# A change to a kernel

A Trainium2 kernel in raw Bass. Each change is traced through the code before it is run; then its result is given, and at the end why.

## The inputs

The reference program's inputs, by name, type and shape:

~~~text
x: float32 [32, 128, 128]
ctx_1024: float32 [32, 77, 128]
g_xattn: float32 [1]
g_ffn: float32 [1]
L0_xattn_w_q: float32 [128, 128]
L0_xattn_w_k: float32 [128, 128]
L0_xattn_w_v: float32 [128, 128]
L0_xattn_w_o: float32 [128, 128]
L0_ffn_sW1: float32 [1, 128, 512]
L0_ffn_sb1: float32 [1, 512]
L0_ffn_sW2: float32 [1, 512, 128]
L0_ffn_sb2: float32 [1, 128]
L0_ffn_rW1: float32 [15, 128, 256]
L0_ffn_rb1: float32 [15, 256]
L0_ffn_rW2: float32 [15, 256, 128]
L0_ffn_rb2: float32 [15, 128]
L0_ffn_gW: float32 [128, 15]
L0_ffn_gb: float32 [15]
~~~

## The kernel

This version passes the check below. Parts that the changes do not touch are left out, as marked.

~~~python
import math
from contextlib import ExitStack
import concourse.bass as bass
from concourse import mybir
P = 128
F32 = mybir.dt.float32
F32R = mybir.dt.float32r
ALU = mybir.AluOpType
ACT = mybir.ActivationFunctionType
AX = mybir.AxisListType
EPS = 1e-5
def flamingo_kernel(nc, x, ctxT, g_xattn, g_ffn, wqT, wkT, wvT, woT, w_chunks, b1_cols, b2_rows,
                    gW, gb, ident, head_of_row, gate_rows, rev_idx, out):
    B, S, D = x.shape
    KP = ctxT.shape[1] // B
    KV = KP - 1
    H, DK = 16, 8
    HQ = P // DK // 4
    GB = 4
    NG = B // GB
    GT = GB * S
    E = gW.shape[1]
    NCH = w_chunks.shape[2]
    CR, CS = 2, 4
    AHEAD = 3
    ROUTE = 25
    assert NCH == CS + E * CR
    SCALE = float(DK) ** -0.5
    BODY = 2 * GB
    LEAD = 3
    HG = H // HQ
    KS = 3 * HQ * DK
    HH = H // 2
    VB = HH * (P + DK) + P // 2
    NF = 4
    PIECES = ((0, None, None), (1, None, 2), (None, None, None), (3, None, None))
    PARTS = (((0, 1), (), (2, 3)), ((), (), (4,)), ((5, 6), (7,), ()), ((), (), ()))
    GR = HQ * DK
    with ExitStack() as ctx:
        def sb(name, shape, dt=F32):
            return ctx.enter_context(nc.sbuf_tensor(name, shape, dt))
        def sem(name):
            return ctx.enter_context(nc.semaphore(name))
# ... lines 44 to 51 left out
        gb_bc = sb("gb_bc", [P, E])
        ident_sb = sb("ident_sb", [P, P])
        head_mask = sb("head_mask", [P, HQ])
        gate_pick = sb("gate_pick", [P, E + 1])
# ... lines 56 to 66 left out
        xnT = sb("xnT", [P, GT])
        q_stack = sb("q_stack", [P, 2, HG, GT], F32R)
        k_stack = sb("k_stack", [P, HG, GB * KP])
        k_heads = sb("k_heads", [P, 2, HG, HQ, GB * KP], F32R)
        max_cols = sb("max_cols", [P, 2, HG, KS + HQ], F32R)
        ident_r = sb("ident_r", [P, P], F32R)
        v_all = sb("v_all", [P, 2, GT])
        v_den = sb("v_den", [P, 2, 2, VB])
# ... lines 75 to 85 left out
        top, total, inverse, place = (sb(n, [P, GB]) for n in ("top", "total", "inverse", "place"))
        gated_g = sb("gated_g", [P, 2, GB, E + 1])
        gatesT = sb("gatesT", [P, 2, GT], F32R)
        lgT = xnT[0:E, :]
        w_hi = k_heads[:].rearrange("p u g h k -> p (u g h k)")[:, 0:2 * NCH * P].rearrange("p (m c f) -> p m c f", m=2, c=NCH)
# ... lines 91 to 99 left out
        psum = ctx.enter_context(nc.psum_tensor("psum", [P, 8, 512], F32))
# ... lines 101 to 106 left out
        passed = sem("passed")
        w_in = sem("w_in")
        x_in = sem("x_in")
        moe_in = sem("moe_in")
        zeroed = sem("zeroed")
        fill_zeroed = sem("fill_zeroed")
        tanh_done = sem("tanh_done")
# ... lines 114 to 120 left out
        v_den_ready = sem("v_den_ready")
        id_ready = sem("id_ready")
        s_done = sem("s_done")
        max_done = sem("max_done")
# ... lines 125 to 148 left out
        b2_split = sem("b2_split")
        gates_fill = sem("gates_fill")
        x2T_done = sem("x2T_done")
        x2_hi_ready = sem("x2_hi_ready")
# ... lines 153 to 169 left out
        def walk(eng, slot):
            for o in range(LEAD):
                slot(0, o)
            with eng.Fori(0, NG // 2 - 1) as i:
                for o in range(LEAD, LEAD + BODY):
                    slot(i, o)
            for o in range(LEAD, LEAD + BODY):
                slot(NG // 2 - 1, o)
        def front_bank(g, j):
            return psum[:, 5 + j % 3, :] if isinstance(g, int) and g == 0 else f_ps
        def prep_bank(i, o, bank):
            return 5 if isinstance(i, int) and i * 2 + o == 0 else bank
        def below(i, o, limit):
            return not isinstance(i, int) or i * BODY + o < limit
        def walk_groups(eng, group):
            group(0, 0)
            with eng.Fori(0, NG // 2 - 1) as i:
                for o in (1, 2):
                    group(i, o)
            group(NG // 2 - 1, 1)
        @block.sync
        def _(sp):
            def load_group(i, u):
                g = i * 2 + u
                sp.wait_ge(x_in, g * 32)
                sp.sem_inc(passed, 1)
                if not isinstance(i, int) or i > 0:
                    sp.wait_ge(front_out, (i * 2 + (u - 1)) * NF)
                    sp.sem_inc(passed, 1)
                sp.dma_start(x_all[:, bass.ds(g * GB, GB), :],
                             x[bass.ds(g * GB, GB), :, :].rearrange("b t d -> t b d")).then_inc(x_in, 16)
                sp.dma_start(ctx_buf[:, u, :], ctxT[:, bass.ds(g * (GB * KP), GB * KP)]).then_inc(x_in, 16)
            load_group(0, 0)
            for dst, src in ((w_kT, wkT), (ident_sb, ident), (w_qT, wqT), (w_vT, wvT), (head_mask, head_of_row), (w_oT, woT)):
                sp.dma_start(dst[:], src).then_inc(w_in, 16)
            load_group(0, 1)
            sp.wait_ge(fill_zeroed, 2)
            for dst, src in ((gates[:, 0:1], g_xattn.rearrange("(a b) -> a b", a=1).partition_broadcast(P)),
                             (gates[:, 1:2], g_ffn.rearrange("(a b) -> a b", a=1).partition_broadcast(P)),
                             (gb_bc[:], gb.rearrange("(a e) -> a e", a=1).partition_broadcast(P)),
                             (rev_sb[:], rev_idx), (gw_sb[:], gW), (gate_pick[:], gate_rows),
                             (b2[0:E + 1, :], b2_rows), (b2[32:32 + E + 1, :], b2_rows), (b1c[:], b1_cols)):
                sp.dma_start(dst, src).then_inc(moe_in, 16)
            with sp.Fori(1, NG // 2) as i:
                for u in range(2):
                    load_group(i, u)
            sp.wait_ge(k_heads_ready, NG)
            sp.wait_ge(v_den_ready, B)
            def load_weights(i, r):
                p = i * 4 + r
                if not isinstance(i, int) or i > 0:
                    sp.wait_ge(w_split, (i * 4 + (r - 3)) * 2)
                    sp.sem_inc(passed, 1)
                sp.dma_start(w_raw[r], w_chunks[:, :, bass.ds(p * 2, 2), :]).then_inc(w_raw_in[r], 16)
            for r in range(4):
                load_weights(0, r)
            with sp.Fori(1, NCH // 8) as i:
                for r in range(4):
                    load_weights(i, r)
            load_weights(NCH // 8, 0)
            def group(i, o):
                j = i * 2 + o
                sp.wait_ge(y_ready, j + 1)
                sp.sem_inc(passed, 1)
                sp.dma_start(out[bass.ds(j * GB, GB), :, :].rearrange("b t d -> t b d"),
                             out_buf[:, o % 2, :].rearrange("p (b d) -> p b d", b=GB)).then_inc(y_out, 16)
                sp.wait_ge(y_out, (j + 1) * 16)
                sp.sem_inc(out_free, 1)
            sp.sem_inc(out_free, 2)
            walk_groups(sp, group)
        @block.gpsimd
        def _(pool):
            pool.memset(half_pow[:], -0.5)
            pool.memset(euler[:], math.e)
            pool.memset(max_cols[:].bitcast(F32), 0.0)
            pool.memset(probs[:], 0.0)
            pool.memset(k_stack[:], -1.0).then_inc(zeroed, 1)
            def rstd(g):
                pool.wait_ge(ln1_var, g + 1)
                nc.gpsimd.tensor_tensor(rstd1[:], var1[:], half_pow[:, 0:GB], ALU.pow).then_inc(ln1_rstd, 1)
            def expand_k(g, u):
                pool.wait_ge(front_out, g * NF + 1)
                pool.sem_inc(passed, 1)
                for hh in range(HQ):
                    ins = nc.gpsimd.tensor_scalar(k_heads[:, u, :, hh, :], k_stack[:], head_mask[:, hh:hh + 1], 1.0, ALU.mult, ALU.mult)
                ins.then_inc(k_heads_ready, 1)
            def place_v(i, o):
                n = i * BODY + o
                u, b = o // GB % 2, o % GB
                pool.wait_ge(front_out, (i * 2 + (o // GB + 1)) * NF)
                pool.sem_inc(passed, 1)
                if o >= 2:
                    pool.wait_ge(av_done, n * 2 - 2)
                    pool.sem_inc(passed, 1)
                for p in range(2):
                    dst = v_den[0:KV, o % 2, p, p * 64:p * 64 + HH * (P + DK)].rearrange("k (h c) -> k h c", h=HH)[:, :, 0:DK]
                    src = v_all[0:KV, u, b * P + p * 64:b * P + p * 64 + 64].rearrange("k (h c) -> k h c", h=HH)
                    ins = nc.gpsimd.tensor_copy(dst, src)
                ins.then_inc(v_den_ready, 1)
            pool.wait_ge(zeroed, 1)
            rstd(0)
            pool.memset(v_den[:], 0.0).then_inc(zeroed, 1)
            pool.wait_ge(zeroed, 2)
            for r in range(2):
                for p in range(2):
                    ones = v_den[:, r, p, (1 - p) * 64:(1 - p) * 64 + HH * (P + DK)].rearrange("k (h c) -> k h c", h=HH)[:, :, 0:DK]
                    ins = pool.memset(ones, 1.0)
            ins.then_inc(zeroed, 1)
            pool.wait_ge(zeroed, 3)
            pool.wait_ge(w_in, 6 * 16)
            expand_k(0, 0)
            rstd(1)
            def slot(i, o):
                if below(i, o, B):
                    place_v(i, o)
                if o % GB == 1 and below(i, o, B - GB):
                    expand_k(i * 2 + o // GB + 1, (o // GB + 1) % 2)
                if o % GB == 3 and below(i, o, B - 2 * GB):
                    rstd(i * 2 + o // GB + 2)
            walk(pool, slot)
            def rstd2_of(k, cols):
                pool.wait_ge(ln2_var, k + 1)
                nc.gpsimd.tensor_tensor(rstd2[:, cols], var2[:, cols], half_pow[:, cols], ALU.pow).then_inc(ln2_rstd, 1)
            rstd2_of(0, slice(0, GB))
            pool.wait_ge(st_done, B * HG)
            for p in range(NCH // 2):
                if p == 4:
                    rstd2_of(1, slice(GB, B - GB))
                    rstd2_of(2, slice(B - GB, B))
                chunks = slice(p * 2, p * 2 + 2)
                pool.wait_ge(w_raw_in[p % 4], (p // 4 + 1) * 16)
                nc.gpsimd.tensor_scalar(w_hi[:, :, chunks, :], w_raw[p % 4], 1.0, 1.0, ALU.mult, ALU.mult).then_inc(w_split, 1)
                pool.wait_ge(w_split, p * 2 + 1)
                nc.gpsimd.tensor_tensor(w_lo[:, :, chunks, :], w_raw[p % 4], w_hi[:, :, chunks, :].bitcast(F32), ALU.subtract).then_inc(w_split, 1)
            def group(i, o):
                j = i * 2 + o
                if not isinstance(j, int) or j < NG - 1:
                    pool.wait_ge(route_step, (j + 1) * ROUTE + 3)
                    pool.sem_inc(passed, 1)
                    nc.gpsimd.tensor_tensor(weights[:], euler[:], logits[:], ALU.pow).then_inc(soft_exp, 1)
            walk_groups(pool, group)
        @block.scalar
        def _(act):
            def leading(i, gi, unit):
                g = i * 2 + gi
                u = gi % 2
                j, hg = unit // HG * 2, unit % HG
                src = front_bank(g, j)[hg * GR:(hg + 1) * GR]
                if hg == 0:
                    act.wait_ge(front_done, g * NF + (j + 1))
                for r in (1, 0) if j == 0 else (2, 0):
                    if j == 0:
                        ins = nc.scalar.activation(k_stack[r * GR:(r + 1) * GR, hg, :].bitcast(F32R), src[:, 0:GB * KP], ACT.Copy)
                    else:
                        ins = nc.scalar.activation(q_stack[r * GR:(r + 1) * GR, u, hg, :], src, ACT.Copy)
                ins.then_inc(front_hi, 1)
            def denominators(i, o):
                n = i * BODY + o
                act.wait_ge(av_done, n * 2 + 2)
                if o >= 1:
                    act.wait_ge(rden_done, n)
                lower, upper = o_ps[o % 2]
                nc.scalar.activation(den[0:64, :], lower[64:128, :], ACT.Copy)
                nc.scalar.activation(den[64:128, :], upper[0:64, :], ACT.Copy).then_inc(den_out, 1)
            act.wait_ge(zeroed, 1)
            for unit in range(2 * HG):
                leading(0, 0, unit)
            act.wait_ge(moe_in, 9 * 16)
            nc.scalar.activation(tanh_g[:], gates[:], ACT.Tanh).then_inc(tanh_done, 1)
            act.wait_ge(fill_zeroed, 2)
            def max_rows(i, o):
                u, b = o // GB % 2, o % GB
                act.wait_ge(mT_done, i * BODY + (o + 1))
                nc.scalar.activation(q_stack[KS:KS + HQ, u, :, b * S:(b + 1) * S],
                                     m_ps[KS:KS + HQ, :].rearrange("r (g s) -> r g s", g=HG), ACT.Copy).then_inc(m_ready, 1)
            def x2_leading(i, o):
                act.wait_ge(x2T_done, i * 2 + (o + 1))
                nc.scalar.activation(x2_hi[:, o % 2, :], psum[:, prep_bank(i, o, 6), :], ACT.Copy).then_inc(x2_hi_ready, 1)
            def exps(i, o, g):
                n = i * BODY + o
                act.wait_ge(st_done, n * 4 + (g + 1))
                if g == 0 and o >= 2:
                    act.wait_ge(av_done, n * 2 - 2)
                nc.scalar.activation(probs[0:KV, o % 2, g * 512:(g + 1) * 512], st_ps[g % 2][0:KV, :],
                                     ACT.Exp, scale=SCALE).then_inc(exp_done, 1)
            def slot(i, o):
                parts = PARTS[o % GB] if below(i, o, B - GB) else ((), (), ())
                if o >= 2 and below(i, o, B + 2):
                    denominators(i, o - 2)
                if below(i, o, B):
                    exps(i, o, 0)
                    exps(i, o, 1)
                for unit in parts[0]:
                    leading(i, o // GB + 1, unit)
                if below(i, o, B):
                    exps(i, o, 2)
                    exps(i, o, 3)
                for unit in parts[1]:
                    leading(i, o // GB + 1, unit)
                if below(i, o + 1, B):
                    max_rows(i, o + 1)
                for unit in parts[2]:
                    leading(i, o // GB + 1, unit)
                if not below(i, o, B + 1):
                    if i * BODY + o == B + 1:
                        x2_leading(0, 0)
            max_rows(0, 0)
            walk(act, slot)
            def logits_turned_out(i, o):
                act.wait_ge(lgT_done, i * 2 + (o + 1))
                nc.scalar.activation(lgT, psum[0:E, prep_bank(i, o, 7), :], ACT.Copy).then_inc(lgT_out, 1)
            def exp_logits(i, o):
                act.wait_ge(route_step, (i * 2 + o) * ROUTE + 3)
                nc.scalar.activation(weights[:], logits[:], ACT.Exp).then_inc(soft_exp, 1)
            def gelu(i, o, c):
                m = (i * 2 + o) * NCH + c
                act.wait_ge(l1_done, m + 1)
                if c < CS:
                    dst = hid_gated[(2 * o + c) % 4]
                    if isinstance(m, int) and m < 4:
                        act.wait_ge(av_done, B * 2)
                    else:
                        act.wait_ge(h_lo_ready, m - 3)
                else:
                    dst = hid[:, c % 2, :]
                    before = (i * 2 + o) * (NCH - CS) + (c - CS - 1)
                    if not isinstance(before, int) or before > 0:
                        act.wait_ge(h_gated, before)
                nc.scalar.activation(dst, psum[:, c % 2, :], ACT.Gelu, bias=b1c[:, c:c + 1]).then_inc(gelu_done, 1)
            def leading_h(i, o, c):
                m = (i * 2 + o) * NCH + c
                if c < CS:
                    act.wait_ge(gelu_done, m + 1)
                else:
                    act.wait_ge(h_gated, (i * 2 + o) * (NCH - CS) + (c - CS + 1))
                if not isinstance(m, int) or m >= 4:
                    act.wait_ge(l2_done, m - 3)
                nc.scalar.activation(h_hi[:, (2 * o + c) % 4, :], hid_gated[(2 * o + c) % 4], ACT.Copy).then_inc(h_hi_ready, 1)
            def gate_leading(i, o):
                act.wait_ge(gT_done, i * 2 + (o + 1))
                nc.scalar.activation(gatesT[0:E + 1, o % 2, :], psum[0:E + 1, prep_bank(i, o, 7), :], ACT.Copy).then_inc(gT_hi, 1)
            def group(i, o):
                last = isinstance(i, int) and i * 2 + o == NG - 1
                for c in range(NCH):
                    if c + 1 < NCH:
                        gelu(i, o, c + 1)
                    elif not last:
                        gelu(i, o + 1, 0)
                    leading_h(i, o, c)
                    if not last:
                        if c == 3:
                            x2_leading(i, o + 1)
                        if c == 7:
                            logits_turned_out(i, o + 1)
                        if c == 31:
                            gate_leading(i, o + 1)
                    if isinstance(i, int) and i * 2 + o == 0 and c == 2:
                        gate_leading(0, 0)
            logits_turned_out(0, 0)
            exp_logits(0, 0)
            gelu(0, 0, 0)
            walk_groups(act, group)
        @block.vector
        def _(dve):
            def front_copy(i, gi, j):
                g = i * 2 + gi
                ps = front_bank(g, j)
                dve.wait_ge(front_done, g * NF + (j + 1))
                if j == 1:
                    nc.vector.tensor_copy(xnT[:], ps).then_inc(front_out, 1)
                else:
                    nc.vector.tensor_copy(v_all[0:KV, gi % 2, :], ps[0:KV, :]).then_inc(front_out, 1)
            def trailing(i, gi, unit):
                g = i * 2 + gi
                u = gi % 2
                j, hg = unit // HG * 2, unit % HG
                src = front_bank(g, j)[hg * GR:(hg + 1) * GR]
                dve.wait_ge(front_hi, g * (2 * HG) + (unit + 1))
                if j == 0:
                    ins = nc.vector.tensor_tensor(k_stack[2 * GR:3 * GR, hg, :].bitcast(F32R), src[:, 0:GB * KP],
                                                  k_stack[0:GR, hg, :], ALU.subtract)
                else:
                    ins = nc.vector.tensor_tensor(q_stack[GR:2 * GR, u, hg, :], src,
                                                  q_stack[0:GR, u, hg, :].bitcast(F32), ALU.subtract)
                if hg == HG - 1:
                    ins.then_inc(front_out, 1)
            def ln1_stats(i, gi):
                g = i * 2 + gi
                dve.wait_ge(x_in, (g + 1) * 32)
                dve.sem_inc(passed, 1)
                for b in range(GB):
                    ins = nc.vector.bn_stats(stats[:, b, :], x_all[:, bass.ds(g * GB + b, 1), :].rearrange("p a d -> p (a d)"))
                ins.then_inc(stats1_done, 1)
                dve.wait_ge(stats1_done, g + 1)
                dve.sem_inc(passed, 1)
                for b in range(GB):
                    ins = nc.vector.bn_aggr(mv1[:, b, :], stats[:, b, :])
                ins.then_inc(mv1_done, 1)
                dve.wait_ge(mv1_done, g + 1)
                nc.vector.tensor_scalar(var1[:], mv1[:, :, 1:2].rearrange("p b a -> p (b a)"), EPS, None, ALU.add).then_inc(ln1_var, 1)
            def ln1_apply(i, gi):
                g = i * 2 + gi
                dve.wait_ge(ln1_rstd, g + 1)
                for b in range(GB):
                    ins = nc.vector.tensor_scalar(xn[:, b, :], x_all[:, bass.ds(g * GB + b, 1), :].rearrange("p a d -> p (a d)"),
                                                  mv1[:, b, 0:1], rstd1[:, b:b + 1], ALU.subtract, ALU.mult)
                ins.then_inc(xn_ready, 1)
            nc.vector.memset(q_stack[KS:P, :, :, :].bitcast(F32), 0.0).then_inc(fill_zeroed, 1)
            ln1_stats(0, 0)
            dve.wait_ge(w_in, 6 * 16)
            nc.vector.tensor_copy(ident_r[:], ident_sb[:]).then_inc(id_ready, 1)
            ln1_apply(0, 0)
            nc.vector.memset(b2[:], 0.0).then_inc(fill_zeroed, 1)
            nc.vector.memset(gatesT[:].bitcast(F32), 0.0).then_inc(gates_fill, 1)
            nc.vector.memset(gated_g[:], 1.0).then_inc(gates_fill, 1)
            dve.wait_ge(zeroed, 2)
            for unit in range(HG):
                trailing(0, 0, unit)
            front_copy(0, 0, 1)
            for unit in range(HG, 2 * HG):
                trailing(0, 0, unit)
            front_copy(0, 0, 3)
            ln1_stats(0, 1)
            def maxima(i, o, g):
                n = i * BODY + o
                if o >= 2 and g == 0:
                    dve.wait_ge(mT_done, n - 1)
                dve.wait_ge(s_done, n * 4 + (g + 1))
                nc.vector.tensor_reduce(max_cols[:, o % 2, g, KS:KS + HQ],
                                        s_ps[g % 2][:, 0:HQ * KP].rearrange("q (h k) -> q h k", h=HQ), AX.X, ALU.max).then_inc(max_done, 1)
            def tile(n):
                return x_all[:, bass.ds(n, 1), :].rearrange("p a d -> p (a d)")
            def residual(i, o):
                n = i * BODY + o
                dve.wait_ge(wo_done, n + 1)
                nc.vector.scalar_tensor_tensor(tile(n), y_ps, tanh_g[:, 0:1], tile(n), ALU.mult, ALU.add).then_inc(x1_done, 1)
            def residual_stats(i, o):
                n = i * BODY + o
                dve.wait_ge(x1_done, n + 1)
                dve.sem_inc(passed, 1)
                nc.vector.bn_stats(stats2[:, bass.ds(n, 1), :].rearrange("p a d -> p (a d)"), tile(n)).then_inc(stats2_done, 1)
            def invert(i, o):
                dve.wait_ge(den_out, i * BODY + (o + 1))
                nc.vector.reciprocal(r_den[:], den[:]).then_inc(rden_done, 1)
            def normalise(i, o):
                n = i * BODY + o
                lower, upper = o_ps[o % 2]
                dve.wait_ge(rden_done, n + 1)
                if o >= 2:
                    dve.wait_ge(wo_done, n - 1)
                nc.vector.tensor_tensor(onT[0:64, o % 2, :], lower[0:64, :], r_den[0:64, :], ALU.mult)
                nc.vector.tensor_tensor(onT[64:128, o % 2, :], upper[64:128, :], r_den[64:128, :], ALU.mult).then_inc(on_ready, 1)
            for g in range(HG):
                maxima(0, 0, g)
            dve.wait_ge(tanh_done, 1)
            def split_small():
                dve.wait_ge(moe_in, 9 * 16)
                nc.vector.tensor_copy(gate_pick_r[:], gate_pick[:])
                nc.vector.tensor_copy(gw_parts[:, 0, :], gw_sb[:]).then_inc(b2_split, 1)
                nc.vector.tensor_copy(b2_parts[:, 0, :], b2[:]).then_inc(b2_split, 1)
                dve.wait_ge(b2_split, 2)
                nc.vector.tensor_tensor(gw_parts[:, 1, :], gw_sb[:], gw_parts[:, 0, :].bitcast(F32), ALU.subtract).then_inc(b2_split, 1)
                nc.vector.tensor_tensor(b2_parts[:, 1, :], b2[:], b2_parts[:, 0, :].bitcast(F32), ALU.subtract).then_inc(b2_split, 1)
            def ln2_stats(k, first, end):
                dve.wait_ge(stats2_done, end)
                for n in range(first, end):
                    ins = nc.vector.bn_aggr(mv2[:, n, :], stats2[:, n, :])
                ins.then_inc(mv2_done, 1)
                dve.wait_ge(mv2_done, k + 1)
                nc.vector.tensor_scalar(var2[:, first:end], mv2[:, first:end, 1:2].rearrange("p b a -> p (b a)"), EPS, None,
                                        ALU.add).then_inc(ln2_var, 1)
            def normalise_group(i, o):
                j = i * 2 + o
                if isinstance(j, int) and j < 2:
                    dve.wait_ge(ln2_rstd, 2 * j + 1)
                if not isinstance(j, int) or j > 0:
                    dve.wait_ge(x2T_done, j)
                    dve.sem_inc(passed, 1)
                for b in range(GB):
                    t = j * GB + b
                    ins = nc.vector.tensor_scalar(xn[:, b, :], x_all[:, bass.ds(t, 1), :].rearrange("p a d -> p (a d)"),
                                                  mv2[:, bass.ds(t, 1), 0:1].rearrange("p a d -> p (a d)"),
                                                  rstd2[:, bass.ds(t, 1)], ALU.subtract, ALU.mult)
                ins.then_inc(xn2_ready, 1)
            def x2_trailing(i, o):
                dve.wait_ge(x2_hi_ready, i * 2 + (o + 1))
                nc.vector.tensor_tensor(x2_lo[:, o % 2, :], psum[:, prep_bank(i, o, 6), :], x2_hi[:, o % 2, :].bitcast(F32), ALU.subtract).then_inc(x2_lo_ready, 1)
            def route(i, o, k):
                j = i * 2 + o
                if k > 0:
                    dve.wait_ge(route_step, j * ROUTE + k)
                    dve.sem_inc(passed, 1)
                r, part = divmod(k - 5, 6)
                def over_e(t):
                    return t[:].unsqueeze(2).broadcast_to([P, GB, E])
                if k == 0:
# ... lines 566 to 581 left out
                elif k == ROUTE - 1:
                    if not isinstance(j, int) or j >= 2:
                        dve.wait_ge(gT_done, j - 1)
                        dve.sem_inc(passed, 1)
                    ins = nc.vector.tensor_tensor(gated_g[:, o % 2, :, 0:E], pick[:], over_e(inverse), ALU.mult)
                elif part == 0:
                    ins = nc.vector.tensor_reduce(top[:], (left if r else weights)[:], AX.X, ALU.max)
# ... lines 589 to 599 left out
            def slot(i, o):
                coming = below(i, o, B - GB)
                parts = PARTS[o % GB] if coming else ((), (), ())
                ended = o >= 2 and below(i, o, B + 2)
                if below(i, o + 1, B):
                    maxima(i, o + 1, 0)
                    maxima(i, o + 1, 1)
                if o >= 3:
                    residual(i, o - 3)
                if ended:
                    invert(i, o - 2)
                if o >= 3:
                    residual_stats(i, o - 3)
                if ended:
                    normalise(i, o - 2)
                if below(i, o + 1, B):
                    maxima(i, o + 1, 2)
                    maxima(i, o + 1, 3)
                for unit in parts[0]:
                    trailing(i, o // GB + 1, unit)
                if coming and o % GB == 0:
                    ln1_apply(i, o // GB + 1)
                if coming and o % GB == 1:
                    front_copy(i, o // GB + 1, 1)
                for unit in parts[1] + parts[2]:
                    trailing(i, o // GB + 1, unit)
                if coming and o % GB == 3:
                    front_copy(i, o // GB + 1, 3)
                if o % GB == 3 and below(i, o, B - 2 * GB):
                    ln1_stats(i, o // GB + 2)
                if not below(i, o, B - 2):
                    first = i * BODY + o - (B - 2)
                    if first == 0:
                        split_small()
                        ln2_stats(0, 0, GB)
                    elif first == 1:
                        ln2_stats(1, GB, B - GB)
                        normalise_group(0, 0)
                    elif first == 3:
                        x2_trailing(0, 0)
                    elif first == 4:
                        ln2_stats(2, B - GB, B)
            walk(dve, slot)
            def gate_trailing(i, o):
                dve.wait_ge(gT_hi, i * 2 + (o + 1))
                nc.vector.tensor_tensor(gatesT[32:32 + E + 1, o % 2, :], psum[0:E + 1, prep_bank(i, o, 7), :],
                                        gatesT[0:E + 1, o % 2, :].bitcast(F32), ALU.subtract).then_inc(gT_lo, 1)
            def gate_hidden(i, o, c):
                j = i * 2 + o
                e = (c - CS) // CR
                dve.wait_ge(gelu_done, j * NCH + (c + 1))
                if (c - CS) % CR == 0:
                    dve.wait_ge(spread_done, j * E + (e + 1))
                dve.wait_ge(h_lo_ready, j * NCH + (c - 3))
                nc.vector.tensor_tensor(hid_gated[(2 * o + c) % 4], hid[:, c % 2, :], psum[:, 2 + e % 2, :], ALU.mult).then_inc(h_gated, 1)
            def trailing_h(i, o, c):
                m = (i * 2 + o) * NCH + c
                q = (2 * o + c) % 4
                dve.wait_ge(h_hi_ready, m + 1)
                if not isinstance(m, int) or m >= 4:
                    dve.wait_ge(l2_done, m - 3)
                nc.vector.tensor_tensor(h_lo[:, q, :], hid_gated[q], h_hi[:, q, :].bitcast(F32), ALU.subtract).then_inc(h_lo_ready, 1)
            def yT_leaves(i, o):
                j = i * 2 + o
                dve.wait_ge(l2_done, (j + 1) * NCH)
                if not isinstance(j, int) or j > 0:
                    dve.wait_ge(y_turned, j)
                nc.vector.tensor_copy(yT_sb, psum[:, 4 + o % 2, :]).then_inc(yT_out, 1)
            def result(i, o):
                j = i * 2 + o
                dve.wait_ge(y_turned, j + 1)
                dve.sem_inc(passed, 1)
                dve.wait_ge(out_free, j + 1)
                dve.sem_inc(passed, 1)
                nc.vector.scalar_tensor_tensor(out_buf[:, o % 2, :], psum[:, 6, :], tanh_g[:, 1:2],
                                               x_all[:, bass.ds(j * GB, GB), :].rearrange("p a d -> p (a d)"),
                                               ALU.mult, ALU.add).then_inc(y_ready, 1)
            def group(i, o):
# ... lines 678 to 708 left out
                if last:
                    yT_leaves(i, o)
                    result(i, o)
            dve.wait_ge(gates_fill, 2)
            for k in range(10):
                route(0, 0, k)
            walk_groups(dve, group)
        @block.tensor
        def _(pe):
            def front(i, gi, j):
                g = i * 2 + gi
                u = gi % 2
                ps = front_bank(g, j)
                if not isinstance(g, int) or g > 0:
                    pe.wait_ge(front_out, g * NF + j)
                elif j >= 3:
                    pe.wait_ge(front_out, j - 2)
                if j == 1:
                    pe.wait_ge(xn_ready, g + 1)
                    for b in range(GB):
                        ins = nc.tensor.transpose(ps[:, b * S:(b + 1) * S], xn[:, b, :], ident_sb[:])
                elif j == 0:
                    pe.wait_ge(x_in, (g + 1) * 32)
                    ins = nc.tensor.matmul(ps[:, 0:GB * KP], w_kT[:], ctx_buf[:, u, :], start=True, stop=True)
                elif j == 2:
                    pe.wait_ge(front_out, g * NF + 2)
                    ins = nc.tensor.matmul(ps, w_qT[:], xnT[:], start=True, stop=True)
                else:
                    for b in range(GB):
                        ins = nc.tensor.matmul(ps[0:KV, b * P:(b + 1) * P], ctx_buf[:, u, b * KP:b * KP + KV], w_vT[:],
                                               start=True, stop=True)
                ins.then_inc(front_done, 1)
            def scores(i, o, g):
                n = i * BODY + o
                u, b = o // GB % 2, o % GB
                if b == 0 and g == 0:
                    pe.wait_ge(k_heads_ready, i * 2 + (o // GB + 1))
                    pe.wait_ge(front_out, (i * 2 + o // GB) * NF + 3)
                if o >= 1 or g >= 2:
                    pe.wait_ge(max_done, n * 4 + (g - 1))
                rhs = k_heads[0:KS, u, g, :, b * KP:(b + 1) * KP]
                nc.tensor.matmul(s_ps[g % 2][:, 0:HQ * KP].rearrange("q (h k) -> q h k", h=HQ),
                                 q_stack[0:KS, u, g, b * S:(b + 1) * S], rhs, start=True, stop=True).then_inc(s_done, 1)
            def turn_max(i, o):
                n = i * BODY + o
                pe.wait_ge(max_done, n * 4 + 4)
                if o >= 4:
                    pe.wait_ge(x1_done, n - 3)
                for g in range(HG):
                    ins = nc.tensor.matmul(m_ps[0:KS + HQ, g * S:(g + 1) * S], max_cols[:, o % 2, g, :], ident_r[:],
                                           start=True, stop=True)
                ins.then_inc(mT_done, 1)
            def scores_t(i, o, g):
                n = i * BODY + o
                u, b = o // GB % 2, o % GB
                if g == 0:
                    pe.wait_ge(m_ready, n + 1)
                if o >= 1 or g >= 2:
                    pe.wait_ge(exp_done, n * 4 + (g - 1))
                for hh in range(HQ):
                    ins = nc.tensor.matmul(st_ps[g % 2][0:KV, hh * S:(hh + 1) * S], k_heads[:, u, g, hh, b * KP:b * KP + KV],
                                           q_stack[:, u, g, b * S:(b + 1) * S], start=True, stop=True)
                ins.then_inc(st_done, 1)
            def values(i, o, p, heads):
                n = i * BODY + o
                if p == 0 and heads[0] == 0:
                    pe.wait_ge(exp_done, n * 4 + 4)
                    pe.wait_ge(v_den_ready, n + 1)
                    if o >= 2:
                        pe.wait_ge(on_ready, n - 1)
                for h in heads:
                    ins = nc.tensor.matmul(o_ps[o % 2][p], v_den[:, o % 2, p, h * P:(h + 1) * P],
                                           probs[:, o % 2, (p * HH + h) * S:(p * HH + h + 1) * S],
                                           start=(h == 0), stop=(h == HH - 1))
                if heads[-1] == HH - 1:
                    ins.then_inc(av_done, 1)
            def project(i, o):
                n = i * BODY + o
                pe.wait_ge(on_ready, n + 1)
                if below(i, o + 3, B):
                    pe.wait_ge(m_ready, n + 4)
                else:
                    pe.wait_ge(x1_done, n)
                nc.tensor.matmul(y_ps, onT[:, o % 2, :], w_oT[:], start=True, stop=True).then_inc(wo_done, 1)
            pe.wait_ge(w_in, 6 * 16)
            pe.wait_ge(id_ready, 1)
            for j in range(NF):
                front(0, 0, j)
            for g in range(HG):
                scores(0, 0, g)
            def turn_x2(i, o):
                j = i * 2 + o
                pe.wait_ge(xn2_ready, j + 1)
                if not isinstance(j, int) or j >= 3:
                    pe.wait_ge(y_ready, j - 2)
                for b in range(GB):
                    ins = nc.tensor.transpose(psum[:, prep_bank(i, o, 6), b * S:(b + 1) * S], xn[:, b, :], ident_sb[:])
                ins.then_inc(x2T_done, 1)
            def slot(i, o):
                pieces = PIECES[o % GB] if below(i, o, B - GB) else (None, None, None)
                now, ahead, behind = below(i, o, B), below(i, o + 1, B), o >= 1 and below(i, o, B + 1)
                early, late = range(HH // 2), range(HH // 2, HH)
                if now:
                    scores_t(i, o, 0)
                    scores_t(i, o, 1)
                if ahead:
                    scores(i, o + 1, 0)
                    scores(i, o + 1, 1)
                if o >= 3:
                    project(i, o - 3)
                if behind:
                    values(i, o - 1, 0, early)
                if ahead:
                    scores(i, o + 1, 2)
                    scores(i, o + 1, 3)
                if pieces[0] is not None:
                    front(i, o // GB + 1, pieces[0])
                if behind:
                    values(i, o - 1, 0, late)
                if now:
                    scores_t(i, o, 2)
                    scores_t(i, o, 3)
                if pieces[1] is not None:
                    front(i, o // GB + 1, pieces[1])
                if behind:
                    values(i, o - 1, 1, early)
                if ahead:
                    turn_max(i, o + 1)
                if pieces[2] is not None:
                    front(i, o // GB + 1, pieces[2])
                if behind:
                    values(i, o - 1, 1, late)
                if not below(i, o, B) and i * BODY + o == B:
                    turn_x2(0, 0)
            turn_max(0, 0)
            walk(pe, slot)
            def logits_turned(i, o):
                j = i * 2 + o
                pe.wait_ge(x2_lo_ready, j + 1)
                if not isinstance(j, int) or j > 0:
                    pe.wait_ge(gT_lo, j)
                ps = psum[0:E, prep_bank(i, o, 7), :]
                nc.tensor.matmul(ps, gw_parts[:, 0, :], x2_hi[:, o % 2, :], start=True, stop=False)
                nc.tensor.matmul(ps, gw_parts[:, 0, :], x2_lo[:, o % 2, :], start=False, stop=False)
                nc.tensor.matmul(ps, gw_parts[:, 1, :], x2_hi[:, o % 2, :], start=False, stop=True).then_inc(lgT_done, 1)
            def turn_logits(i, o):
                pe.wait_ge(lgT_out, i * 2 + (o + 1))
                pe.sem_inc(passed, 1)
                for b in range(GB):
                    ins = nc.tensor.transpose(psum[:, prep_bank(i, o, 7), b * E:(b + 1) * E], lgT[:, b * S:(b + 1) * S], ident_sb[0:E, 0:E])
                ins.then_inc(lg_done, 1)
            def turn_gates(i, o):
                pe.wait_ge(route_step, (i * 2 + (o + 1)) * ROUTE)
                for b in range(GB):
                    ins = nc.tensor.transpose(psum[0:E + 1, prep_bank(i, o, 7), b * S:(b + 1) * S], gated_g[:, o % 2, b, :], ident_sb[:])
                ins.then_inc(gT_done, 1)
            def spread_gates(i, o, e):
                j = i * 2 + o
                if e == 0:
                    pe.wait_ge(gT_lo, j + 1)
                before = j * (NCH - CS) + (e - 1) * CR
                if not isinstance(before, int) or before > 0:
                    pe.wait_ge(h_gated, before)
                nc.tensor.matmul(psum[:, 2 + e % 2, :], gate_pick_r[:, e:e + 1].broadcast_to([P, P]), gatesT[:, o % 2, :],
                                 start=True, stop=True).then_inc(spread_done, 1)
            def layer1(i, o, c):
                j = i * 2 + o
                m = j * NCH + c
                if not isinstance(m, int) or m >= 2:
                    pe.wait_ge(gelu_done, m - 1)
                if isinstance(j, int) and j == 0 and c % 2 == 0:
                    pe.wait_ge(w_split, c + 2)
                ps = psum[:, c % 2, :]
                nc.tensor.matmul(ps, w_hi[:, 0, c, :], x2_hi[:, o % 2, :], start=True, stop=False)
                nc.tensor.matmul(ps, w_hi[:, 0, c, :], x2_lo[:, o % 2, :], start=False, stop=False)
                nc.tensor.matmul(ps, w_lo[:, 0, c, :], x2_hi[:, o % 2, :], start=False, stop=True).then_inc(l1_done, 1)
            def layer2(i, o, c):
                m = (i * 2 + o) * NCH + c
                q = (2 * o + c) % 4
                pe.wait_ge(h_hi_ready, m + 1)
                pe.wait_ge(h_lo_ready, m + 1)
                ps = psum[:, 4 + o % 2, :]
                nc.tensor.matmul(ps, w_hi[:, 1, c, :], h_hi[:, q, :], start=False, stop=False, skip_group_check=True)
                nc.tensor.matmul(ps, w_hi[:, 1, c, :], h_lo[:, q, :], start=False, stop=False, skip_group_check=True)
                nc.tensor.matmul(ps, w_lo[:, 1, c, :], h_hi[:, q, :], start=False, stop=c == NCH - 1, skip_group_check=True).then_inc(l2_done, 1)
            def start_yT(i, o):
                j = i * 2 + o
                if not isinstance(j, int) or j >= 2:
                    pe.wait_ge(yT_out, j - 1)
                for k, part in enumerate((x2_hi, x2_lo)):
                    nc.tensor.matmul(psum[:, 4 + o % 2, :], ident_r[:], part[:, o % 2, :], start=k == 0, stop=False, skip_group_check=True)
            def output_biases(i, o):
                pe.wait_ge(gT_lo, i * 2 + (o + 1))
                for part in range(2):
                    nc.tensor.matmul(psum[:, 4 + o % 2, :], b2_parts[:, part, :], gatesT[:, o % 2, :], start=False, stop=False, skip_group_check=True)
            def turn_yT(i, o):
                j = i * 2 + o
                pe.wait_ge(yT_out, j + 1)
                if not isinstance(j, int) or j < NG - 2:
                    pe.wait_ge(x2_lo_ready, j + 3)
                elif j == NG - 1:
                    pe.wait_ge(y_ready, j)
                for b in range(GB):
                    ins = nc.tensor.transpose(psum[:, 6, b * S:(b + 1) * S], yT_sb[:, b * S:(b + 1) * S], ident_sb[:])
                ins.then_inc(y_turned, 1)
            def group(i, o):
                first = isinstance(i, int) and i * 2 + o == 0
                last = isinstance(i, int) and i * 2 + o == NG - 1
                for c in range(NCH):
                    ahead = c + AHEAD
                    if ahead < NCH:
# ... lines 920 to 951 left out
_INS = ["x", "ctxT", "g_xattn", "g_ffn", "wqT", "wkT", "wvT", "woT", "w_chunks", "b1_cols", "b2",
        "gW", "gb", "ident", "head_of_row", "gate_rows", "rev_idx"]
def kernel(**inputs):
# ... lines 955 to 979 left out
    for name in _INS:
        a = np.ascontiguousarray(data[name])
        arrays[f"in_{name}"] = a
        args.append(nc.dram_tensor(f"in_{name}", a.shape, mybir.dt.from_np(a.dtype), kind="ExternalInput").ap())
    shape = data["x"].shape
    args.append(nc.dram_tensor("out_0", shape, F32, kind="ExternalOutput").ap())
# ... lines 986 to 989 left out
~~~

## The check

Each version is built for the chip and then run in the instruction-level simulator with its race detector on. The run must end, and the outputs must be finite and agree with the reference within bounds. A version can fail by a data race, a semaphore race, a deadlock, NaN or inf, wrong values, a read of memory that it has not written, or a refusal by the build. The simulator fills memory that was never written with NaN and refuses most reads of bytes that still belong to an earlier tile.

## Change 1, to the kernel above

~~~diff
--- before.py
+++ after.py
@@ -268,6 +268,8 @@
                 ins.then_inc(v_den_ready, 1)
             pool.wait_ge(zeroed, 1)
             rstd(0)
+            pool.wait_ge(w_in, 6 * 16)
+            expand_k(0, 0)
             pool.memset(v_den[:], 0.0).then_inc(zeroed, 1)
             pool.wait_ge(zeroed, 2)
             for r in range(2):
@@ -276,8 +278,6 @@
                     ins = pool.memset(ones, 1.0)
             ins.then_inc(zeroed, 1)
             pool.wait_ge(zeroed, 3)
-            pool.wait_ge(w_in, 6 * 16)
-            expand_k(0, 0)
             rstd(1)
             def slot(i, o):
                 if below(i, o, B):
@@ -331,6 +331,8 @@
                 lower, upper = o_ps[o % 2]
                 nc.scalar.activation(den[0:64, :], lower[64:128, :], ACT.Copy)
                 nc.scalar.activation(den[64:128, :], upper[0:64, :], ACT.Copy).then_inc(den_out, 1)
+            act.wait_ge(w_in, 6 * 16)
+            nc.scalar.activation(ident_r[:], ident_sb[:], ACT.Copy).then_inc(id_ready, 1)
             act.wait_ge(zeroed, 1)
             for unit in range(2 * HG):
                 leading(0, 0, unit)
@@ -476,16 +478,14 @@
                 ins.then_inc(xn_ready, 1)
             nc.vector.memset(q_stack[KS:P, :, :, :].bitcast(F32), 0.0).then_inc(fill_zeroed, 1)
             ln1_stats(0, 0)
-            dve.wait_ge(w_in, 6 * 16)
-            nc.vector.tensor_copy(ident_r[:], ident_sb[:]).then_inc(id_ready, 1)
             ln1_apply(0, 0)
             nc.vector.memset(b2[:], 0.0).then_inc(fill_zeroed, 1)
-            nc.vector.memset(gatesT[:].bitcast(F32), 0.0).then_inc(gates_fill, 1)
-            nc.vector.memset(gated_g[:], 1.0).then_inc(gates_fill, 1)
-            dve.wait_ge(zeroed, 2)
+            dve.wait_ge(zeroed, 1)
             for unit in range(HG):
                 trailing(0, 0, unit)
             front_copy(0, 0, 1)
+            nc.vector.memset(gatesT[:].bitcast(F32), 0.0).then_inc(gates_fill, 1)
+            nc.vector.memset(gated_g[:], 1.0).then_inc(gates_fill, 1)
             for unit in range(HG, 2 * HG):
                 trailing(0, 0, unit)
             front_copy(0, 0, 3)
@@ -791,7 +791,6 @@
                     pe.wait_ge(x1_done, n)
                 nc.tensor.matmul(y_ps, onT[:, o % 2, :], w_oT[:], start=True, stop=True).then_inc(wo_done, 1)
             pe.wait_ge(w_in, 6 * 16)
-            pe.wait_ge(id_ready, 1)
             for j in range(NF):
                 front(0, 0, j)
             for g in range(HG):
@@ -840,6 +839,7 @@
                     values(i, o - 1, 1, late)
                 if not below(i, o, B) and i * BODY + o == B:
                     turn_x2(0, 0)
+            pe.wait_ge(id_ready, 1)
             turn_max(0, 0)
             walk(pe, slot)
             def logits_turned(i, o):
~~~

### Trace

1. Hunks in order.
- Pool: `pool.wait_ge(w_in, 6 * 16)` and `expand_k(0, 0)` move ahead of the `v_den` zeroing. Touches `k_heads`, `k_stack`, `head_mask`, `front_out`, `k_heads_ready`.
- Pool: the old place of those two lines is emptied; `rstd(1)` follows `zeroed` 3 directly.
- Scalar: new `w_in` wait and a Copy from `ident_sb` to `ident_r`, with `id_ready` +1.
- Vector: its `w_in` wait and `ident_r` copy go; `zeroed` 2 becomes 1; the `gatesT` and `gated_g` fills move behind `front_copy(0, 0, 1)`.
- Tensor: the `id_ready` wait leaves the place before `front`.
- Tensor: it returns just before `turn_max(0, 0)`.

2. Constants: HQ = 128/8/4 = 4, HG = 4, GR = 32, KS = 96, NF = 4.

3. Does the early `expand_k(0, 0)` close a cycle? It waits for `front_out` 1, which comes from `trailing(0, 0, 3)`. Before that, Vector needs `x_in` 32, `ln1_rstd` 1, `zeroed` 1 and `front_hi` 1 to 4. Pool gives `zeroed` 1 with the `k_stack` memset and `ln1_rstd` 1 with `rstd(0)`, both ahead of the moved call. Scalar gives `front_hi` after `w_in` 96, `zeroed` 1 and `front_done` 1. Tensor gives `front_done` 1 after `w_in` 96 and `x_in` 32. With the old `zeroed` 2 on Vector there would be a cycle, since that increment now follows `expand_k`; the change to 1 removes it.

4. Does `expand_k` read complete bytes? `k_stack` rows 0-63 come from Scalar, rows 64-95 from Vector, rows 96-127 from the memset. `front_out` 1 follows the last trailing unit, and each unit waited for its `front_hi`. Pool itself passed `zeroed` 1 for the memset, and `head_mask` is covered by the moved `w_in` wait. The four writes precede `ins.then_inc(k_heads_ready, 1)`; nothing reads `k_heads` sooner.

5. Which of Vector's accesses leaned on `zeroed` 2? The second increment stands for `v_den` only, and Vector's printed lines name no `v_den`. Its write of `k_stack[64:96]` needs the `k_stack` memset, which is `zeroed` 1. `max_cols` was filled before `k_stack`; each Q7 core starts an instruction after its own share of the one before, as the Trainium skill's GPSIMD page says, so the completed third memset covers it. The first `maxima` also waits for `s_done`, behind `k_heads_ready` 1.

6. Can scores running before the `v_den` zeroing expose it? `values` waits `v_den_ready` n + 1. `place_v` is issued by Pool after `zeroed` 3, so both the zeros and the ones have landed. No printed line lets `k_heads_ready` stand for `v_den`.

7. The new Scalar Copy: fp32 SBUF in, F32R SBUF out, 128 partitions, legal for the engine; `leading` already produces F32R by the same function. `ident_sb` is one of the six DMAs, and only the full 96 passes. `id_ready` has one incrementer now, reaching 1.

8. What else did the early `id_ready` wait give Tensor? It implied the `q_stack[KS:P]` memset. `scores` reads only rows 0:96. `scores_t` reads all 128, behind `m_ready`; Scalar passes `fill_zeroed` 2 before `max_rows(0, 0)`, so the zeros are in place. `front` uses `ident_sb`, covered by Tensor's own `w_in` wait. The first `ident_r` reader is `turn_max(0, 0)`, directly after the moved wait; `start_yT` is later on the same queue.

9. Does Vector lose a needed `w_in` wait? Its remaining printed inputs from DMA are `x_all` (`x_in`) and the small tensors (`moe_in` 144). None is among the six.

10. The moved fills: `gates_fill` still reaches 2, and `dve.wait_ge(gates_fill, 2)` stands before `route(0, 0, 0)`. Scalar's `gatesT` write follows `gT_done`, behind `route_step` 25. Safe by that chain. Part of `route` and `group` is left out.

11. PSUM at the start: bank 5 holds j = 0. Scalar may read quadrant 1 while Vector reads quadrant 0, since trailing unit h follows leading unit h. The Trainium skill's PSUM page has different quadrants of a bank running clean. Tensor rewrites bank 5 for j = 3 only after `front_out` 1, when both readers are done. j = 1 goes to bank 6, j = 2 to bank 7.

12. Group 1: `leading` for unit 0 rewrites `k_stack`. In `slot(0, 0)` it sits behind `exps(0, 0, 0)`, which needs `st_done`, hence `k_heads_ready` 1; the read by `expand_k(0, 0)` is over. `rstd(1)` waits `ln1_var` 2, issued later on Vector. No cycle there.

13. Weighing: no fault was found. The riskiest access is Pool's early read of `k_stack` under Vector's lowered wait, closed by `pool.wait_ge(front_out, g * NF + 1)` with `dve.wait_ge(zeroed, 1)`. The version is expected to pass.

Verdict before the run: it passes the check (chance of passing: 94 in 100).

### Result

The version passed the check.

## Why change 1 passed

A near version failed with a data race:

~~~text
RaceCondition: Single-core race (core 0)
READ(k_stack) without proper synchronization with prior op WRITE(k_stack) which is Activation instruction #6, but this READ is only synchronized with Activation instructions through #5.
Prior Instruction I-595 : ACT Activation out=[dt.float32r@k_stack_set+40560:[[1248, 32], [1, 312]]] in=[dt.float32@psum_set+264704:[[4096, 32], [1, 312]], 0, 1, 0] func=ActivationFunctionType.Copy 
[cut]
~~~

From that version to this one:

~~~diff
--- before.py
+++ after.py
@@ -482,9 +482,7 @@
             nc.vector.memset(b2[:], 0.0).then_inc(fill_zeroed, 1)
             dve.wait_ge(zeroed, 1)
-            for unit in range(HG // 2):
+            for unit in range(HG):
                 trailing(0, 0, unit)
             front_copy(0, 0, 1)
-            for unit in range(HG // 2, HG):
-                trailing(0, 0, unit)
             nc.vector.memset(gatesT[:].bitcast(F32), 0.0).then_inc(gates_fill, 1)
             nc.vector.memset(gated_g[:], 1.0).then_inc(gates_fill, 1)
~~~

The place where this could most easily have broken is the value that `expand_k(0, 0)` waits for: `front_out`, `g * NF + 1` = 1. `front_out` is a bare count, raised both by the last `trailing` unit of a half and by `front_copy`, so 1 means "`k_stack` complete" only if the last of the four k units increments first. In the passing version `for unit in range(HG):` stands wholly before `front_copy(0, 0, 1)`. The first increment is therefore `if hg == HG - 1: ins.then_inc(front_out, 1)` at unit 3, after waits for `front_hi` 1 to 4, which cover Scalar's eight k writes.

The near version ran only units 0 and 1 before `front_copy(0, 0, 1)`. That copy gave `front_out` 1 with `front_hi` known only to 2, and Pool's read of `k_stack` could start early.

The message fits. If Scalar's instructions are numbered from 1, `ident_r` is #1, units 0 and 1 are #2 to #5, and unit 2's first `k_stack` write is #6; the read was ordered only through #5. The message does not print the reader's id; it is likely `expand_k(0, 0)`. The rule comes from the code (a count met by whichever increment is first) and from the message.

The trace in hindsight. The forecast was right, by the right cause. Step 4 decided it with "`front_out` 1 follows the last trailing unit", backed by step 3's naming of `trailing(0, 0, 3)`; the near run shows what happens when that order is lost.

Step 5 is false in "the completed third memset covers it": the memset carrying `zeroed` 1 is Pool's fifth, of `k_stack`; the third is that of `max_cols`. The conclusion stands.

Step 10 touched `route` and `group`, partly left out, and said so. The pass settles for the simulator the doubts about `zeroed` 1, `v_den`, `gates_fill` and the moved `id_ready` wait. It settles nothing about the chip.

To carry over. When fills or copies are reordered around a loop that ends in an increment of a shared counting semaphore, check for each early wait on that count which increment reaches it first and which writes that increment really follows.
